# A change to a kernel

A Trainium2 kernel in raw Bass. Each change is traced through the code before it is run; then its result is given, and at the end why.

## The inputs

From the reference program:

~~~python
kernel_name = 'mk_conv_attn_hybrid_d2_conv_nchw512_r2_d289b2'
~~~

The reference program's inputs, by name, type and shape:

~~~text
x: float32 [8, 256, 32, 32]
L0_conv_norm_w: float32 [256]
L0_conv_norm_b: float32 [256]
L0_conv_qkv_w: float32 [768, 256]
L0_conv_qkv_b: float32 [768]
L0_conv_proj_w: float32 [256, 256]
L0_conv_proj_b: float32 [256]
L1_attn_W_K: float32 [256, 256]
L1_attn_b_K: float32 [256]
L1_attn_W_Q: float32 [256, 256]
L1_attn_b_Q: float32 [256]
L1_attn_W_V: float32 [256, 256]
L1_attn_b_V: float32 [256]
L1_attn_W_O: float32 [256, 256]
L1_attn_b_O: float32 [256]
L1_ffn_expert_sel: float32 [32, 256]
L1_ffn_keys: float32 [32, 256, 64]
L1_ffn_values: float32 [32, 64, 256]
~~~

## The kernel

This version passes the check below. Parts that the changes do not touch are left out, as marked.

~~~python
from contextlib import ExitStack
import numpy as np
import concourse.bass as bass
from concourse import mybir
ACT = mybir.ActivationFunctionType
ALU = mybir.AluOpType
AX_X = mybir.AxisListType.X
F32 = mybir.dt.float32
F32R = mybir.dt.float32r
BF16 = mybir.dt.bfloat16
P = 128
HALF = 512
HEADS_PER_GROUP = 4
MASKED = -1.0e30
def spread(main, side):
    out, done = [], 0
    for n, step in enumerate(main):
        out.append(step)
        upto = len(side) * (n + 1) // len(main)
        out += side[done:upto]
        done = upto
    return out
def rows_later(steps, by=2):
    out, held = [], []
    for s in steps:
        if s[0] == "row":
            held.append([s, by])
            continue
        out.append(s)
        for h in held:
            h[1] -= 1
        out += [h[0] for h in held if h[1] == 0]
        held = [h for h in held if h[1] > 0]
    return out + [h[0] for h in held]
class Steps:
    def __init__(self, tiles, halves, channel_tiles, expert_tiles):
        self.tiles, self.halves, self.groups, self.experts = tiles, halves, channel_tiles, expert_tiles
    def qk(self, st, g, halves=None):
        out = []
        for hf in range(self.halves) if halves is None else halves:
            out += [("qk", st, g, "q", hf), ("qk", st, g, "k", hf), ("stack", st, g, hf)]
        return out
    def v(self, st):
        return [("v", st, n) for n in range(self.tiles // 2)]
    def top(self, st, g, hf):
        per_half = self.tiles // self.halves
        out = []
        for j in range(HEADS_PER_GROUP):
            out += [("top", st, g, j, i) for i in range(per_half * hf, per_half * (hf + 1))] + [("row", st, g, j, hf)]
        return out
    def mix(self, st, g, hf, wide):
        last = self.tiles // self.halves * (hf + 1) if st else self.tiles
        return [("mix", st, g, hf, k, wide) for k in range(last)]
    def out(self, st, hf):
        return [("out", st, hf, ct) for ct in range(self.groups)]
    def first(self):
        return [("stats",), ("gn",), ("split", 0), ("split", 1)] + self.qk(0, 0) + self.v(0)[:2]
    def experts_of(self, tops):
        ups = [("up", hf, j) for hf in range(self.halves) for j in range(self.experts)]
        steps = spread(ups, tops) if tops else ups
        at = steps.index(("up", 0, self.experts - 1)) + 1
        behind = at + 2 if tops else at
        return steps[:at] + [("lower", 0)] + steps[at:behind] + [("down", 0)] + steps[behind:] + [("lower", 1)]
    def batch(self, experts):
        tops = rows_later(self.top(0, 0, 0) + self.top(0, 0, 1) + self.top(0, 1, 0) + self.top(0, 1, 1))
        if experts:
            steps = self.qk(0, 1, [0]) + [("logits",)] + self.v(0)[2:] + self.qk(0, 1, [1]) + [("inputs",)]
            steps += tops[:3] + [("turn",)] + tops[3:10] + self.experts_of(tops[10:])
        else:
            steps = self.v(0)[2:] + self.qk(0, 1) + tops
        a, b, c, d = (self.mix(0, g, hf, True) for hf in (0, 1) for g in (0, 1))
        steps += a[:1] + ([("down", 1)] if experts else []) + a[1:] + b[:1] + [("norm", 0, 0, 0), b[1], ("div", 0, 0, 0), b[2], ("fin", 0, 0, 0)] + b[3:]
        steps += c[:1] + [("norm", 0, 1, 0), c[1], ("div", 0, 1, 0), c[2], ("fin", 0, 1, 0), c[3]] + self.out(0, 0)
        steps += [c[4], ("lna", 0, 0), c[5], ("lnb", 0, 0), c[6], c[7], ("parts", 0)]
        steps += d[:1] + [("norm", 0, 0, 1), d[1]] + self.qk(1, 0, [0]) + [("div", 0, 0, 1), d[2], ("fin", 0, 0, 1)]
        t = rows_later(self.top(1, 0, 0))
        steps += d[3:5] + spread(d[5:8] + self.v(1)[:2], t)
        e, f, g, h = (self.mix(1, g, hf, hf == g) for hf in (0, 1) for g in (0, 1))
        t = rows_later(self.top(1, 1, 0))
        steps += e[:1] + [("norm", 0, 1, 1)] + self.qk(1, 1, [0]) + [("div", 0, 1, 1), e[1], e[2], ("fin", 0, 1, 1)]
        steps += [e[3]] + t[:3] + self.out(0, 1) + t[3:8] + [("lna", 0, 1)] + t[8:]
        steps += f[:1] + [("norm", 1, 0, 0), ("lnb", 0, 1), f[1], f[2], ("parts", 1), ("div", 1, 0, 0)]
        steps += self.qk(1, 0, [1]) + [("fin", 1, 0, 0)] + self.v(1)[2:]
        steps += spread([f[3]] + self.qk(1, 1, [1]), rows_later(self.top(1, 0, 1)))
        m = [g[1], ("div", 1, 1, 0), g[2], ("fin", 1, 1, 0)] + g[3:]
        t = rows_later(self.top(1, 1, 1))
        steps += g[:1] + [("norm", 1, 1, 0)] + spread(m[:-1], t[:-1]) + [m[-1], t[-1]]
        steps += h[:1] + [("norm", 1, 0, 1), h[1], ("div", 1, 0, 1), h[2], ("fin", 1, 0, 1), ("stats",), h[3]]
        steps += self.out(1, 0) + [("gn",), h[4], ("lna", 1, 0), h[5], ("split", 0), ("lnb", 1, 0), h[6], h[7]]
        steps += [("norm", 1, 1, 1), ("div", 1, 1, 1)] + self.qk(0, 0, [0]) + [("fin", 1, 1, 1)] + self.v(0)[:2]
        steps += self.out(1, 1)
        steps += [("split", 1), ("lna", 1, 1)] + self.qk(0, 0, [1]) + [("lnb", 1, 1)]
        return steps
    def last(self):
        return [("logits",), ("inputs",), ("turn",)] + self.experts_of([]) + [("down", 1)]
LINKS = {"stats": 3, "gn": 8, "div": 2, "lna": 1, "lnb": 5, "logits": 5}
N_CONSTS = 15
def events(steps):
    kinds = {}
    def add(kind, key):
        kinds.setdefault(kind, {})[key] = len(kinds.get(kind, {})) + 1
    turn = {"one": 0, "two": 0}
    def use(bank, key):
        add(f"{bank}{turn[bank] % 2}", key)
        turn[bank] += 1
    for s in steps:
        kind = s[0]
        add(kind, s)
        if kind in ("gn", "qk", "v", "out", "lna", "lnb", "logits", "turn", "up"):
            use("one", s)
        if kind == "mix":
            for n in range(2 if s[5] else HEADS_PER_GROUP):
                use("two" if s[5] else "one", s + (n,))
        if kind in ("top", "row"):
            use("two", s)
        if kind in ("norm", "down"):
            add("acc", s)
        if kind in ("split", "parts", "inputs"):
            add("acts", s)
        if kind == "stack":
            add(f"stacks{s[2]}{s[3]}", s[:3])
        for n in range(LINKS.get(kind, 0)):
            add("link", s + (n,))
    return kinds
def kernel_body(nc: bass.Bass, x, mats, vecs, norm_wb, sel_t, experts, out, w_dram):
    B, C, T = x.shape
    E = sel_t.shape[2]
    H = experts.shape[0] * P // E
    CT = C // P
    NH = T // HALF
    TT = T // P
    PH = HALF // P
    G = HEADS_PER_GROUP
    HD = P // G
    MID = 3 * HD
    ET = E * H // P
    EPT = P // H
    RING = 4
    SCALE = float(HD) ** -0.5
    NORM_GROUP = C // 32
    STACK = 16 * 3
    assert NH == 2 and ET * NH % RING == 0 and 4 * C == T
    plan = Steps(TT, NH, CT, ET)
    SECTIONS = {"first": plan.first(), "head": plan.batch(False), "body": plan.batch(True), "last": plan.last()}
    EVENTS = {name: events(steps) for name, steps in SECTIONS.items()}
    BEFORE = {"first": [], "head": ["first"], "body": ["first", "head"], "last": ["first", "head"]}
    class Section:
        def __init__(self, name, it=None):
            self.name, self.it = name, it
            self.steps, self.no = SECTIONS[name], EVENTS[name]
        def total(self, name, kind):
            return len(EVENTS[name].get(kind, {}))
        def value(self, kind, n, each=1):
            n += sum(self.total(b, kind) for b in BEFORE[self.name])
            if self.name == "body":
                return ((self.it - 1) * self.total("body", kind) + n) * each
            if self.name == "last":
                return ((B - 1) * self.total("body", kind) + n) * each
            return n * each
        def any(self, kind, n):
            value = n + sum(self.total(b, kind) for b in BEFORE[self.name])
            return value + ((B - 1) * self.total("body", kind) if self.name == "last" else 0) > 0
        def bank(self, u):
            return next((b, self.no[b][u]) for b in ("one0", "one1", "two0", "two1") if u in self.no.get(b, {}))
    def cols(st, i):
        return P * (i + 1) if st else T
    def first(st, hf, k):
        return max(0, P * (k - PH * hf)) if st else 0
    def last_tile(st, hf):
        return (PH * (hf + 1) if st else TT) - 1
    def last_mix(sec, s):
        _, st, g, hf = s
        return next(m for m in sec.no["mix"] if m[1:5] == (st, g, hf, last_tile(st, hf)))
    def half(hf):
        return slice(HALF * hf, HALF * hf + HALF)
    with ExitStack() as ctx:
        def sb(name, shape, dt=F32):
            return ctx.enter_context(nc.sbuf_tensor(name, shape, dt))
        def sem(name):
            return ctx.enter_context(nc.semaphore(name))
        w_hi = sb("w_hi", [P, 8, CT, C], F32R)
        w_lo = sb("w_lo", [P, 8, CT, C], F32R)
        bias = sb("bias", [P, 8, CT])
        gnw = sb("gnw", [P, 2, CT])
        sel_w = sb("sel_w", [P, CT, E])
# ... lines 186 to 191 left out
        block_w = sb("block_w", [P, P])
        ones32 = sb("ones32", [P, HD])
        x_in = sb("x_in", [P, CT, T])
        x_res = sb("x_res", [P, CT, T])
        xt = sb("xt", [P, CT, HALF])
        xn = sb("xn", [P, CT, T])
        act_hi = sb("act_hi", [P, CT, T], F32R)
# ... lines 199 to 201 left out
        q_st, k_st = stacks[:, 0, :, :, :], stacks[:, 1, :, :, :]
        v_sb = sb("v_sb", [P, TT, C])
        probs = sb("probs", [P, 2, G, HALF])
        squares = sb("squares", [P, CT, HALF])
        tops = sb("tops", [P, G, TT], BF16)
        rsum = sb("rsum", [P, HALF])
        o_sb = sb("o_sb", [P, HALF])
        var_sb = sb("var_sb", [P, HALF])
        rstd = sb("rstd", [P, HALF])
        st6 = sb("st6", [P, CT, NH, 6])
        mv = sb("mv", [P, CT, 2])
        small = sb("small", [P, 8, CT, 2])
        expert_sb = sb("expert_sb", [P, RING, CT * P + C])
        pad_sel = sb("pad_sel", [P, TT, E + 8])
        top8 = sb("top8", [P, TT, 8])
        w_turn = sb("w_turn", [P, NH, P])
        rtmp = squares[:, 0, :]
        w_tok = squares[:, 0, 0:TT * E].rearrange("p (i e) -> p i e", e=E)
        rest = squares[:, 1, 0:TT * (E + 8)].rearrange("p (i e) -> p i e", e=E + 8)
        gated = probs[:, 0, :, :]
        keys_parts = nat[:, 0, :].rearrange("p (r c) -> p r c", r=4)
        vals_parts = nat[:, 1, :].rearrange("p (r c) -> p r c", r=4)
        gated_hi = nat[:, 2, :].rearrange("p (r t) -> p r t", r=2)
        gated_lo = nat[:, 3, :].rearrange("p (r t) -> p r t", r=2)
        gate_bc = probs[:, 1, :, :]
        ps_two = ctx.enter_context(nc.psum_tensor("ps_two", [P, 2, T], F32))
        ps_one = ctx.enter_context(nc.psum_tensor("ps_one", [P, 2, HALF], F32))
        ps_acc = ctx.enter_context(nc.psum_tensor("ps_acc", [P, 2, HALF], F32))
        passed = sem("passed")
        passed_too = sem("passed_too")
        consts = sem("consts")
        fills = sem("fills")
        weights_in = sem("weights_in")
        weights_hi = sem("weights_hi")
        weights_lo = sem("weights_lo")
        x_loaded = sem("x_loaded")
        bank_full = {b: sem(f"{b}_full") for b in ("one0", "one1", "two0", "two1")}
        bank_read = {b: sem(f"{b}_read") for b in ("one0", "one1", "two0", "two1")}
# ... lines 240 to 245 left out
        xt_ready = sem("xt_ready")
        logged = sem("logged")
        inverse = sem("inverse")
        ln_root = sem("ln_root")
        xn_ready = sem("xn_ready")
        acts_hi = sem("acts_hi")
        acts_lo = sem("acts_lo")
        nat_hi_ready = sem("nat_hi_ready")
        stacked = [[[sem(f"stacked{g}_{hf}_{j}") for j in range(G)] for hf in range(NH)] for g in range(CT)]
        v_ready = sem("v_ready")
        row_ready = sem("row_ready")
        mixed = sem("mixed")
        acc_read = sem("acc_read")
        out_read = sem("out_read")
        att_ready = sem("att_ready")
        att_hi = sem("att_hi")
        att_lo = sem("att_lo")
        squared = sem("squared")
        gates = sem("gates")
        gates_out = sem("gates_out")
        gate_in = [sem(f"gate_in{n}") for n in range(RING)]
        expert_in = [sem(f"expert_in{n}") for n in range(RING)]
        keys_up = sem("keys_up")
        keys_down = sem("keys_down")
        vals_up = sem("vals_up")
# ... lines 271 to 275 left out
        def f(ap):
            return ap.bitcast(F32)
        def run(eng, emit):
            emit(Section("first"), None)
            emit(Section("head"), 0)
            with eng.Fori(1, B) as it:
                emit(Section("body", it), it)
            emit(Section("last"), B)
        block = ctx.enter_context(nc.Block())
        @block.sync
        def _(sp):
            sp.dma_start(x_in[:, :, :], x[0].rearrange("(k p) t -> p k t", p=P)).then_inc(x_loaded, 16)
            sp.dma_start(probs[:, :, :, :].rearrange("p a g t -> p (a g t)"),
                         mats.rearrange("p m k c -> p (m k c)")).then_inc(weights_in, 16)
            sp.dma_start(bias[:, :, :], vecs).then_inc(weights_in, 16)
            sp.dma_start(gnw[:, :, :], norm_wb).then_inc(weights_in, 16)
            sp.dma_start(sel_w[:, :, :], sel_t).then_inc(weights_in, 16)
            def emit(sec, it):
                def hold(semaphore, kind, n, each=1):
                    sp.wait_ge(semaphore, sec.value(kind, n, each))
                    sp.sem_inc(passed, 1)
                def read(u):
                    b, n = sec.bank(u)
                    hold(bank_read[b], b, n)
# ... lines 300 to 332 left out
            last = Section("last")
            sp.wait_ge(gates_out, last.value("turn", 1, 16 * TT))
            for hf in range(NH):
                sp.wait_ge(stored[hf], last.value("turn", 1, 16))
        @block.gpsimd
        def _(pool):
# ... lines 339 to 344 left out
            pool.memset(mean_w[:], 1.0 / C).then_inc(consts, 1)
            pool.memset(ones32[:], 1.0).then_inc(consts, 1)
            pool.wait_ge(consts, 8)
            for m, value in ((ident, 1.0), (ident_bf, 1.0), (minus_bf, -1.0)):
# ... lines 349 to 362 left out
            def emit(sec, it):
                def hold(semaphore, kind, n, each=1):
                    pool.wait_ge(semaphore, sec.value(kind, n, each))
                    pool.sem_inc(passed_too, 1)
                def load_expert(m):
                    pool.dma_start(expert_sb[:, m % RING, :], experts[m % ET]).then_inc(expert_in[m % RING], 16)
                def load_gates(m):
                    hf, j = divmod(m, ET)
                    row = w_dram[EPT * j:EPT * j + EPT, half(hf)]
                    pool.dma_start(gate_bc[:, m % RING, :],
                                   bass.AP(row.tensor, row.offset, [[T, EPT], [0, H], [1, HALF]])
                                   ).then_inc(gate_in[m % RING], 16)
                def lower(m, upper_parts, parts, c, lowered):
                    pool.wait_ge(upper_parts, sec.value("up", m + 1))
                    pool.tensor_tensor(parts[:, 2 + m % 2, :], expert_sb[:, m % RING, c:c + C],
                                       f(parts[:, m % 2, :]), ALU.subtract).then_inc(lowered, 1)
# ... lines 379 to 407 left out
        def _(pe):
            def split(acc, lhs, rhs, start, stop):
                (lh, ll), (rh, rl) = lhs, rhs
                pe.matmul(acc, lh, rh, start=start, stop=False)
                pe.matmul(acc, lh, rl, start=False, stop=False)
                return pe.matmul(acc, ll, rh, start=False, stop=stop)
            def parts(m, k, lo, hi):
                return w_hi[:, m, k, lo:hi], w_lo[:, m, k, lo:hi]
            def expert(both, m, n):
                return both[:, m % 2, P * n:P * n + P], both[:, 2 + m % 2, P * n:P * n + P]
            def acts(k, lo, hi):
                return act_hi[:, k, lo:hi], act_lo[:, k, lo:hi]
            def emit(sec, it):
                def bank(u):
                    b, n = sec.bank(u)
                    if sec.any(b, n - 1):
                        pe.wait_ge(bank_read[b], sec.value(b, n - 1))
                    return (ps_one if b[:3] == "one" else ps_two)[:, int(b[3]), :]
                def filled(mm, u):
                    mm.then_inc(bank_full[sec.bank(u)[0]], 1)
                def read(u):
                    b, n = sec.bank(u)
                    pe.wait_ge(bank_read[b], sec.value(b, n))
                def maxima(s):
                    _, st, g, j, hf = s
                    u = ("top", st, g, j, PH * hf + PH - 1)
                    others = [("top", st, g, j, i) for i in range(PH * hf, PH * hf + PH - 1)]
                    others = [o for o in others if sec.bank(o)[0] != sec.bank(u)[0]]
                    return others[-1:] + [u]
                def times_values(s):
                    _, st, g, hf, k, wide = s
                    a = first(st, hf, k)
                    n = 2 if wide else G
                    read(s + (n - 2,))
                    read(s + (n - 1,))
                    if k == 0:
                        if g == 0:
                            pe.wait_ge(v_ready, sec.value("v", sec.no["v"][("v", st, (last_tile(st, hf) - 1) // 2)]))
                        if sec.any("acc", sec.no["acc"][("norm", st, g, hf)] - 1):
                            pe.wait_ge(acc_read, sec.value("acc", sec.no["acc"][("norm", st, g, hf)] - 1))
                        if sec.any("norm", sec.no["norm"][("norm", st, g, hf)] - 1):
                            pe.wait_ge(out_read, sec.value("norm", sec.no["norm"][("norm", st, g, hf)] - 1))
                    for j in range(G):
                        c = P * g + HD * j
                        pe.matmul(ps_acc[HD * j:HD * j + HD, 0, a:HALF], v_sb[:, k, c:c + HD],
                                  probs[:, sec.no["mix"][s] % 2, j, a:HALF],
                                  start=(k == 0), stop=(k == last_tile(st, hf)))
                def sums(s):
                    _, st, g, hf, k, _ = s
                    a = first(st, hf, k)
                    for j in range(G):
                        mm = pe.matmul(ps_acc[HD * j:HD * j + HD, 1, a:HALF], ones32[:],
                                       probs[:, sec.no["mix"][s] % 2, j, a:HALF],
                                       start=(k == 0), stop=(k == last_tile(st, hf)))
                    mm.then_inc(mixed, 1)
                def times_down(hf, j):
                    m = hf * ET + j
                    pe.wait_ge(gated_down, sec.value("up", m + 1))
                    pe.wait_ge(vals_down, sec.value("up", m + 1))
                    if j == 0:
                        pe.wait_ge(acc_read, sec.value("acc", sec.no["acc"][("down", hf)] - 1))
                    for ct in range(CT):
                        mm = split(ps_acc[:, ct, :], expert(vals_parts, m, ct), (gated_hi[:, m % 2, :], gated_lo[:, m % 2, :]),
                                   j == 0, j == ET - 1)
                    mm.then_inc(downed, 1)
                for s in sec.steps:
                    kind = s[0]
                    if kind == "gn":
                        pe.wait_ge(gn_stats, sec.value("gn", sec.no["gn"][s]))
                        filled(pe.matmul(bank(s)[:, 0:2 * CT], block_w[:],
                                         small[:, 0, :, :].rearrange("p k s -> p (k s)"),
                                         start=True, stop=True), s)
                    elif kind == "qk":
                        _, st, g, w, hf = s
                        key = ("parts", hf) if st else ("split", hf)
                        if g == 0:
                            pe.wait_ge(acts_lo, sec.value("acts", sec.no["acts"][key]))
                        acc = bank(s)
                        m = 4 * st + "qk".index(w)
                        for k in range(CT):
                            mm = split(acc, parts(m, k, P * g, P * g + P),
                                       acts(k, HALF * hf, HALF * hf + HALF), k == 0, k == CT - 1)
                        filled(mm, s)
                    elif kind == "v":
                        _, st, n = s
# ... lines 493 to 499 left out
                    elif kind == "top":
# ... lines 501 to 507 left out
                        for c0 in range(0, n_keys, HALF):
# ... lines 509 to 512 left out
                            if diag:
                                mm = pe.matmul(acc[:, c1 - P:c1], ident_bf[:], mask_qk[:], start=False, stop=True)
                        filled(mm, s)
                    elif kind == "row":
                        _, st, g, j, hf = s
                        for u in maxima(s):
                            if sec.bank(u)[0] != sec.bank(s)[0]:
                                read(u)
                        acc = bank(s)
                        for i in range(PH * hf, PH * hf + PH):
                            mm = pe.matmul(acc[MID:MID + 1, P * i:P * i + P], tops[:, j, i:i + 1], minus_bf[:],
                                           start=True, stop=True)
                        filled(mm, s)
                    elif kind == "mix":
                        _, st, g, hf, k, wide = s
                        if k == 0:
                            pe.wait_ge(row_ready, sec.value("row", sec.no["row"][("row", st, g, G - 1, hf)]))
                        a = first(st, hf, k)
                        diag = st == 1 and k >= PH * hf
                        per = 2 if wide else 1
                        for n in range(G // per):
                            if n == G // per // 2 and k > 0:
                                times_values(("mix", st, g, hf, k - 1, wide))
                            u = s + (n,)
                            acc = bank(u)
                            for j in range(per * n, per * n + per):
                                at = acc[:, HALF * (j % per):HALF * (j % per) + HALF]
                                mm = pe.matmul(at[:, a:HALF], k_st[0:MID + 1, g, j, P * k:P * k + P],
                                               q_st[0:MID + 1, g, j, HALF * hf + a:HALF * hf + HALF],
                                               start=True, stop=not diag)
                                if diag:
                                    mm = pe.matmul(at[:, a:a + P], ident_bf[:], mask_kq[:], start=False, stop=True)
                            filled(mm, u)
                        if k > 0:
                            sums(("mix", st, g, hf, k - 1, wide))
                    elif kind == "norm":
                        _, st, g, hf = s
                        times_values(last_mix(sec, s))
                        sums(last_mix(sec, s))
                    elif kind == "out":
                        _, st, hf, ct = s
                        pe.wait_ge(att_lo, sec.value("fin", sec.no["fin"][("fin", st, CT - 1, hf)]))
                        acc = bank(s)
                        for k in range(CT):
                            mm = split(acc, parts(4 * st + 3, k, P * ct, P * ct + P),
                                       acts(k, HALF * hf, HALF * hf + HALF), k == 0, k == CT - 1)
                        filled(mm, s)
                    elif kind == "lna":
                        _, ln, hf = s
                        for ct in range(CT):
                            read(("out", ln, hf, ct))
                        acc = bank(s)
                        for k in range(CT):
                            mm = pe.matmul(acc, mean_w[:], x_res[:, k, half(hf)], start=(k == 0), stop=(k == CT - 1))
                        filled(mm, s)
                    elif kind == "lnb":
                        pe.wait_ge(squared, sec.value("lnb", sec.no["lnb"][s]))
                        acc = bank(s)
                        for k in range(CT):
                            mm = pe.matmul(acc, mean_w[:], squares[:, k, :], start=(k == 0), stop=(k == CT - 1))
                        filled(mm, s)
                    elif kind == "logits":
                        pe.wait_ge(xn_ready, sec.value("lnb", 0))
# ... lines 576 to 610 left out
        def _(act):
            act.preload_act_table_set("natural_log_exp_and_others")
            staged = probs[:, :, :, :].rearrange("p a g t -> p (a g t)")
            act.wait_ge(weights_in, 64)
            act.copy(w_hi[:, :, :, :].rearrange("p m k c -> p (m k c)"), staged).then_inc(weights_hi, 1)
            act.wait_ge(weights_lo, 1)
            def emit(sec, it):
                def full(u):
                    b, n = sec.bank(u)
                    act.wait_ge(bank_full[b], sec.value(b, n))
                    return (ps_one if b[:3] == "one" else ps_two)[:, int(b[3]), :]
                def read(u):
                    b, n = sec.bank(u)
                    act.wait_ge(bank_read[b], sec.value(b, n))
                def done(ins, u):
                    ins.then_inc(bank_read[sec.bank(u)[0]], 1)
                def logarithms():
                    return sec.value("gn", gn_seen) + sec.value("lnb", lnb_seen) + sec.value("div", div_seen)
                def inverse_root(out_, var, ready):
                    act.activation(out_, var, ACT.Ln).then_inc(logged, 1)
                    act.wait_ge(logged, logarithms())
                    act.activation(out_, out_, ACT.Exp, scale=-0.5).then_inc(ready, 1)
                def upper_keys(m):
                    r = m % RING
                    act.wait_ge(expert_in[r], (sec.value("turn", 0) * (NH * ET // RING) + m // RING + 1) * 16)
                    act.copy(keys_parts[:, m % 2, :], expert_sb[:, r, 0:C]).then_inc(keys_up, 1)
                gn_seen = lnb_seen = div_seen = 0
                for s in sec.steps:
                    kind = s[0]
                    if kind == "gn":
                        gn_seen += 1
                        act.wait_ge(gn_var, sec.value("gn", gn_seen))
                        inverse_root(small[:, 5, :, 0], small[:, 4, :, 0], gn_root)
                    elif kind == "split":
                        hf = s[1]
                        act.wait_ge(xt_ready, sec.value("split", sec.no["split"][s]))
                        if sec.name != "first":
                            read(("out", 1, hf, CT - 1))
                        act.copy(act_hi[:, :, half(hf)], xt[:, :, :]).then_inc(acts_hi, 1)
                    elif kind == "qk":
                        _, st, g, w, hf = s
                        acc = full(s)
                        if w == "q":
                            other = 1 - g
                            n = {(0, 0): 2, (0, 1): 0, (1, 0): 1, (1, 1): 1}[(st, g)] if sec.name != "first" else 0
                            for j in range(G):
                                if sec.any(f"stacks{other}{hf}", n):
                                    act.wait_ge(stacked[other][hf][j], sec.value(f"stacks{other}{hf}", n, STACK))
                        m = 4 * st + "qk".index(w)
                        act.activation(nat[:, 2 * "qk".index(w), half(hf)], acc, ACT.Identity,
                                       bias=bias[:, m, g:g + 1]).then_inc(nat_hi_ready, 1)
                    elif kind == "v":
                        _, st, n = s
                        done(act.copy(v_sb[:, 2 * n:2 * n + 2, :].rearrange("p i c -> p (i c)"), full(s)), s)
                        b, number = sec.bank(s)
                        act.wait_ge(bank_read[b], sec.value(b, number))
# ... lines 667 to 669 left out
                        b, n = sec.bank(s)
                        full(s)
                        done(act.copy(q_st[MID:MID + 1, g, j, half(hf)],
                                      ps_two[MID:MID + 1, int(b[3]), half(hf)]), s)
                        act.wait_ge(bank_read[b], sec.value(b, n))
                        act.sem_inc(row_ready, 1)
                    elif kind == "mix":
                        _, st, g, hf, k, wide = s
                        a = first(st, hf, k)
                        n = sec.no["mix"][s]
                        if sec.any("mix", n - 2):
                            act.wait_ge(mixed, sec.value("mix", n - 2))
                        if n <= 2 and sec.name == "body":
                            act.wait_ge(acc_read, sec.value("acc", sec.no["acc"][("down", NH - 1)]))
                        per = 2 if wide else 1
                        for i in range(G // per):
                            acc = full(s + (i,)).rearrange("p (g t) -> p g t", g=per)
                            done(act.activation(probs[:, n % 2, per * i:per * i + per, a:HALF], acc[:, :, a:HALF],
                                                ACT.Exp, scale=SCALE), s + (i,))
                    elif kind == "norm":
                        _, st, g, hf = s
                        act.wait_ge(mixed, sec.value("mix", sec.no["mix"][last_mix(sec, s)]))
                        if sec.any("norm", sec.no["norm"][s] - 1):
                            act.wait_ge(att_ready, sec.value("div", sec.no["norm"][s] - 1))
                        act.copy(o_sb[:], ps_acc[:, 0, :]).then_inc(out_read, 1)
                    elif kind == "div":
                        _, st, g, hf = s
                        if sec.any("lnb", lnb_seen):
                            act.wait_ge(xn_ready, sec.value("lnb", lnb_seen))
                        div_seen += 1
                        act.wait_ge(acc_read, sec.value("acc", sec.no["acc"][("norm",) + s[1:]]))
                        act.activation(rstd[:], rsum[:], ACT.Ln).then_inc(logged, 1)
                        act.wait_ge(logged, logarithms())
                        act.activation(rstd[:], rstd[:], ACT.Exp, scale=-1.0).then_inc(inverse, 1)
                    elif kind == "fin":
                        _, st, g, hf = s
                        act.wait_ge(att_ready, sec.value("div", sec.no["norm"][("norm",) + s[1:]]))
                        act.activation(act_hi[:, g, half(hf)], rsum[:], ACT.Identity,
                                       bias=bias[:, 4 * st + 2, g:g + 1]).then_inc(att_hi, 1)
                    elif kind == "lna":
                        _, ln, hf = s
                        read(s)
                        n = lnb_seen
                        if sec.any("lnb", n):
                            act.wait_ge(squared_read, sec.value("lnb", n))
                        act.activation(squares[:, :, :], xn[:, :, half(hf)], ACT.Square).then_inc(squared, 1)
                    elif kind == "lnb":
# ... lines 717 to 719 left out
                        if sec.any("lnb", lnb_seen - 1):
                            act.wait_ge(xn_ready, sec.value("lnb", lnb_seen - 1))
                        act.wait_ge(att_ready, sec.value("div", div_seen))
                        inverse_root(rstd[:], var_sb[:], ln_root)
                    elif kind == "parts":
# ... lines 725 to 739 left out
                    elif kind == "up":
# ... lines 741 to 747 left out
                        act.copy(gated_hi[:, m % 2, :], gated[:, m % RING, :]).then_inc(gated_up, 1)
                        act.copy(vals_parts[:, m % 2, :], expert_sb[:, m % RING, C:2 * C]).then_inc(vals_up, 1)
                    elif kind == "logits":
                        done(act.activation(w_tok, full(s)[:, 0:TT * E].rearrange("p (i e) -> p i e", e=E),
# ... lines 752 to 754 left out
        def _(dve):
# ... lines 756 to 766 left out
            def emit(sec, it):
                def full(u):
                    b, n = sec.bank(u)
                    dve.wait_ge(bank_full[b], sec.value(b, n))
                    return (ps_one if b[:3] == "one" else ps_two)[:, int(b[3]), :]
                def read(u):
                    b, n = sec.bank(u)
                    dve.wait_ge(bank_read[b], sec.value(b, n))
                def done(ins, u):
                    ins.then_inc(bank_read[sec.bank(u)[0]], 1)
                def lower(m):
                    dve.wait_ge(gated_up, sec.value("up", m + 1))
                    dve.tensor_tensor(gated_lo[:, m % 2, :], gated[:, m % RING, :], f(gated_hi[:, m % 2, :]), ALU.subtract).then_inc(gated_down, 1)
                links = [0]
                def link(ins):
                    links[0] += 1
                    ins.then_inc(linked, 1)
                    dve.wait_ge(linked, sec.value("link", links[0]))
                def refine(y, var, tmp):
                    link(dve.tensor_tensor(tmp, var, y, ALU.mult))
                    link(dve.tensor_tensor(tmp, tmp, y, ALU.mult))
                    link(dve.tensor_scalar(tmp, tmp, -0.5, 1.5, ALU.mult, ALU.add))
                    link(dve.tensor_tensor(y, y, tmp, ALU.mult))
                for s in sec.steps:
                    kind = s[0]
                    if kind == "stats":
# ... lines 793 to 803 left out
                        dve.tensor_tensor(small[:, 0, :, 1], small[:, 1, :, 0], mv[:, :, 1],
                                          ALU.add).then_inc(gn_stats, 1)
                    elif kind == "gn":
                        n = sec.no["gn"][s]
# ... lines 808 to 813 left out
                        dve.tensor_scalar(small[:, 4, :, 0], small[:, 3, :, 1], 1e-5, None,
                                          ALU.add).then_inc(gn_var, 1)
                        dve.wait_ge(gn_root, sec.value("gn", n))
                        refine(small[:, 5, :, 0], small[:, 4, :, 0], small[:, 5, :, 1])
# ... lines 818 to 825 left out
                    elif kind == "split":
                        hf = s[1]
                        n = sec.no["split"][s]
                        if sec.any("acts", sec.no["acts"][s] - 1):
                            dve.wait_ge(acts_lo, sec.value("acts", sec.no["acts"][s] - 1))
                        for k in range(CT):
                            ins = dve.tensor_scalar(xt[:, k, :], x_in[:, k, half(hf)], small[:, 6, k, 0:1],
                                                    small[:, 7, k, 0:1], ALU.mult, ALU.add)
                        ins.then_inc(xt_ready, 1)
                        dve.wait_ge(xt_ready, sec.value("split", n))
# ... lines 836 to 838 left out
                    elif kind == "qk":
                        _, st, g, w, hf = s
                        m, n = 4 * st + "qk".index(w), 2 * "qk".index(w)
                        acc = full(s)
                        dve.wait_ge(nat_hi_ready, sec.value("qk", sec.no["qk"][s]))
                        done(dve.scalar_tensor_tensor(out=nat[:, n + 1, half(hf)], in0=acc, scalar=bias[:, m, g:g + 1],
                                                      in1=f(nat[:, n, half(hf)]), op0=ALU.add,
                                                      op1=ALU.subtract), s)
                    elif kind == "top":
                        _, st, g, j, i = s
                        acc = full(s)
                        if i % PH == 0:
                            if sec.any("row", sec.no["row"][("row", st, g, j, i // PH)] - G):
                                dve.wait_ge(row_ready, sec.value("row", sec.no["row"][("row", st, g, j, i // PH)] - G))
                        done(dve.reduce_max(tops[:, j, i:i + 1], acc[:, 0:cols(st, i)], AX_X), s)
                    elif kind == "norm":
                        _, st, g, hf = s
                        dve.wait_ge(mixed, sec.value("mix", sec.no["mix"][last_mix(sec, s)]))
                        if sec.any("fin", sec.no["norm"][s] - 1):
                            dve.wait_ge(att_lo, sec.value("fin", sec.no["norm"][s] - 1))
                        dve.tensor_copy(rsum[:], ps_acc[:, 1, :]).then_inc(acc_read, 1)
                    elif kind == "div":
                        _, st, g, hf = s
                        dve.wait_ge(inverse, sec.value("div", sec.no["div"][s]))
                        link(dve.tensor_tensor(rsum[:], rsum[:], rstd[:], ALU.mult))
                        link(dve.scalar_tensor_tensor(out=rsum[:], in0=rsum[:], scalar=-2.0, in1=rstd[:],
                                                      op0=ALU.add, op1=ALU.mult))
                        dve.wait_ge(out_read, sec.value("div", sec.no["div"][s]))
                        dve.scalar_tensor_tensor(out=rsum[:], in0=o_sb[:], scalar=-1.0, in1=rsum[:],
                                                 op0=ALU.mult, op1=ALU.mult).then_inc(att_ready, 1)
                    elif kind == "fin":
                        _, st, g, hf = s
                        n = sec.no["fin"][s]
                        dve.wait_ge(att_ready, sec.value("div", n))
                        dve.wait_ge(att_hi, sec.value("fin", n))
                        dve.scalar_tensor_tensor(out=act_lo[:, g, half(hf)], in0=rsum[:],
                                                 scalar=bias[:, 4 * st + 2, g:g + 1],
                                                 in1=f(act_hi[:, g, half(hf)]),
                                                 op0=ALU.add, op1=ALU.subtract).then_inc(att_lo, 1)
                    elif kind == "out":
                        _, st, hf, ct = s
                        acc = full(s)
                        before = x_res if st else x_in
                        if st == 0 and sec.name == "body":
                            dve.wait_ge(stored[hf], sec.value("turn", 1, 16))
                        done(dve.scalar_tensor_tensor(out=x_res[:, ct, half(hf)], in0=acc,
                                                      scalar=bias[:, 4 * st + 3, ct:ct + 1],
                                                      in1=before[:, ct, half(hf)], op0=ALU.add, op1=ALU.add), s)
                    elif kind == "lna":
                        _, ln, hf = s
# ... lines 889 to 942 left out
                    elif kind == "down":
# ... lines 944 to 946 left out
                        dve.tensor_tensor(x_res[:, 1, half(hf)], ps_acc[:, 1, :], x_res[:, 1, half(hf)],
                                          ALU.add).then_inc(acc_read, 1)
                assert links[0] == len(sec.no.get("link", {})), (sec.name, links[0])
            run(dve, emit)
def next_batch(it, batches):
    return it + 1 if isinstance(it, int) else (it + 1) % batches
def kernel(**inputs):
# ... lines 954 to 957 left out
    T = Hh * Ww
    CT = C // P
# ... lines 960 to 968 left out
    E, _, H = keys.shape
    ET = E * H // P
    def by_partition(m):
        return np.moveaxis(m.reshape(m.shape[:-1] + (CT, P)), -1, 0)
# ... lines 973 to 984 left out
    args = [nc.dram_tensor(n, v.shape, mybir.dt.from_np(v.dtype), kind="ExternalInput").ap()
            for n, v in arrays.items()]
    out = nc.dram_tensor("out_dram", (B, C, T), F32, kind="ExternalOutput").ap()
    w_dram = nc.dram_tensor("gates_dram", (E, T), F32, kind="Internal").ap()
# ... lines 989 to 992 left out
~~~

## The check

Each version is built for the chip and then run in the instruction-level simulator with its race detector on. The run must end, and the outputs must be finite and agree with the reference within bounds. A version can fail by a data race, a semaphore race, a deadlock, NaN or inf, wrong values, a read of memory that it has not written, or a refusal by the build. The simulator fills memory that was never written with NaN and refuses most reads of bytes that still belong to an earlier tile.

## Change 1, to the kernel above

~~~diff
--- before.py
+++ after.py
@@ -95,6 +95,8 @@
         return [("logits",), ("inputs",), ("turn",)] + self.experts_of([]) + [("down", 1)]
 LINKS = {"stats": 3, "gn": 8, "div": 2, "lna": 1, "lnb": 5, "logits": 5}
 N_CONSTS = 15
+def added_up(s):
+    return s[1] == 0 and s[4] < 7
 def events(steps):
     kinds = {}
     def add(kind, key):
@@ -115,6 +117,8 @@
             use("two", s)
         if kind in ("norm", "down"):
             add("acc", s)
+        if kind == "mix" and added_up(s):
+            add("add", s)
         if kind in ("split", "parts", "inputs"):
             add("acts", s)
         if kind == "stack":
@@ -168,9 +172,11 @@
         return max(0, P * (k - PH * hf)) if st else 0
     def last_tile(st, hf):
         return (PH * (hf + 1) if st else TT) - 1
+    def mix_at(sec, st, g, hf, k):
+        return next(m for m in sec.no["mix"] if m[1:5] == (st, g, hf, k))
     def last_mix(sec, s):
         _, st, g, hf = s
-        return next(m for m in sec.no["mix"] if m[1:5] == (st, g, hf, last_tile(st, hf)))
+        return mix_at(sec, st, g, hf, last_tile(st, hf))
     def half(hf):
         return slice(HALF * hf, HALF * hf + HALF)
     with ExitStack() as ctx:
@@ -224,6 +230,7 @@
         gated_hi = nat[:, 2, :].rearrange("p (r t) -> p r t", r=2)
         gated_lo = nat[:, 3, :].rearrange("p (r t) -> p r t", r=2)
         gate_bc = probs[:, 1, :, :]
+        psums = expert_sb[:, :, :]
         ps_two = ctx.enter_context(nc.psum_tensor("ps_two", [P, 2, T], F32))
         ps_one = ctx.enter_context(nc.psum_tensor("ps_one", [P, 2, HALF], F32))
         ps_acc = ctx.enter_context(nc.psum_tensor("ps_acc", [P, 2, HALF], F32))
@@ -255,6 +262,7 @@
         v_ready = sem("v_ready")
         row_ready = sem("row_ready")
         mixed = sem("mixed")
+        added = sem("added")
         acc_read = sem("acc_read")
         out_read = sem("out_read")
         att_ready = sem("att_ready")
@@ -449,16 +457,24 @@
                             pe.wait_ge(out_read, sec.value("norm", sec.no["norm"][("norm", st, g, hf)] - 1))
                     for j in range(G):
                         c = P * g + HD * j
-                        pe.matmul(ps_acc[HD * j:HD * j + HD, 0, a:HALF], v_sb[:, k, c:c + HD],
-                                  probs[:, sec.no["mix"][s] % 2, j, a:HALF],
-                                  start=(k == 0), stop=(k == last_tile(st, hf)))
+                        mm = pe.matmul(ps_acc[HD * j:HD * j + HD, 0, a:HALF], v_sb[:, k, c:c + HD],
+                                       probs[:, sec.no["mix"][s] % 2, j, a:HALF],
+                                       start=(k == 0), stop=(k == last_tile(st, hf)))
+                    if added_up(s):
+                        mm.then_inc(mixed, 1)
                 def sums(s):
                     _, st, g, hf, k, _ = s
                     a = first(st, hf, k)
+                    last = k == last_tile(st, hf)
                     for j in range(G):
                         mm = pe.matmul(ps_acc[HD * j:HD * j + HD, 1, a:HALF], ones32[:],
                                        probs[:, sec.no["mix"][s] % 2, j, a:HALF],
-                                       start=(k == 0), stop=(k == last_tile(st, hf)))
+                                       start=(k == 0 or st == 0), stop=last and st == 1)
+                    if st == 0:
+                        pe.wait_ge(added, sec.value("add", sec.no["add"][mix_at(sec, st, g, hf, k - 1)]))
+                        for j in range(G):
+                            mm = pe.matmul(ps_acc[HD * j:HD * j + HD, 1, :], ones32[:], psums[:, j, :],
+                                           start=False, stop=True)
                     mm.then_inc(mixed, 1)
                 def times_down(hf, j):
                     m = hf * ET + j
@@ -543,7 +559,7 @@
                                 if diag:
                                     mm = pe.matmul(at[:, a:a + P], ident_bf[:], mask_kq[:], start=False, stop=True)
                             filled(mm, u)
-                        if k > 0:
+                        if k > 0 and not added_up(("mix", st, g, hf, k - 1, wide)):
                             sums(("mix", st, g, hf, k - 1, wide))
                     elif kind == "norm":
                         _, st, g, hf = s
@@ -635,6 +651,7 @@
                     act.wait_ge(expert_in[r], (sec.value("turn", 0) * (NH * ET // RING) + m // RING + 1) * 16)
                     act.copy(keys_parts[:, m % 2, :], expert_sb[:, r, 0:C]).then_inc(keys_up, 1)
                 gn_seen = lnb_seen = div_seen = 0
+                adds_seen = []
                 for s in sec.steps:
                     kind = s[0]
                     if kind == "gn":
@@ -679,6 +696,9 @@
                         n = sec.no["mix"][s]
                         if sec.any("mix", n - 2):
                             act.wait_ge(mixed, sec.value("mix", n - 2))
+                        if len(adds_seen) > 1 and sec.any("add", adds_seen[-2]):
+                            act.wait_ge(added, sec.value("add", adds_seen[-2]))
+                        adds_seen.append(sec.no["add"].get(s, adds_seen[-1] if adds_seen else 0))
                         if n <= 2 and sec.name == "body":
                             act.wait_ge(acc_read, sec.value("acc", sec.no["acc"][("down", NH - 1)]))
                         per = 2 if wide else 1
@@ -851,6 +871,18 @@
                             if sec.any("row", sec.no["row"][("row", st, g, j, i // PH)] - G):
                                 dve.wait_ge(row_ready, sec.value("row", sec.no["row"][("row", st, g, j, i // PH)] - G))
                         done(dve.reduce_max(tops[:, j, i:i + 1], acc[:, 0:cols(st, i)], AX_X), s)
+                    elif kind == "mix" and added_up(s):
+                        _, st, g, hf, k, wide = s
+                        n = sec.no["add"][s]
+                        for u in range(2 if wide else G):
+                            read(s + (u,))
+                        if k == 0:
+                            if sec.any("mix", sec.no["mix"][s] - 1):
+                                dve.wait_ge(mixed, sec.value("mix", sec.no["mix"][s] - 1))
+                            dve.tensor_copy(psums, probs[:, sec.no["mix"][s] % 2, :, :]).then_inc(added, 1)
+                        else:
+                            dve.wait_ge(added, sec.value("add", n - 1))
+                            dve.tensor_tensor(psums, psums, probs[:, sec.no["mix"][s] % 2, :, :], ALU.add).then_inc(added, 1)
                     elif kind == "norm":
                         _, st, g, hf = s
                         dve.wait_ge(mixed, sec.value("mix", sec.no["mix"][last_mix(sec, s)]))
~~~

### Trace

1. The diff, hunk by hunk.
 - `added_up(s)` selects stage 0 mixes with k < 7. `events` gains a kind "add".
 - `mix_at` is factored out of `last_mix`.
 - `psums = expert_sb[:, :, :]` is a new name over the expert ring. `added` is a new semaphore.
 - PE: `times_values` increments `mixed` for added mixes. `sums` for st == 0 runs only at k = 7, waits `added`, and accumulates `psums` into ps_acc bank index 1.
 - PE mix: `sums` is skipped where the previous k was added.
 - ACT mix: a new wait on `added` before `probs` is rewritten.
 - DVE mix: a new branch that waits on bank_read and `mixed`, then copies or adds `probs` into `psums` and increments `added`.

2. Shapes. NH == 2 gives T = 1024, and 4 * C == T gives C = 256, CT = 2, TT = 8, G = 4, HD = 32. `expert_sb` is [128, 4, 256 + 256] = [128, 4, 512], the shape of one `probs` slot [128, 4, 512]. A matmul on `psums[:, j, :]` has 512 fp32 columns, one PSUM bank. The DVE operands are SBUF fp32 and start at the same partition. All operands are legal and no SBUF is added.

3. Index of k. A mix tuple is ("mix", st, g, hf, k, wide), so s[1] is st and s[4] is k. Seven adds occur per (g, hf), with four groups, so 28 "add" events per batch. The DVE increments `added` once for each. The counts agree.

4. PSUM flags at k = 7, st = 0. For each j, `start=(k == 0 or st == 0)` is true, then `psums` comes with start False. Does one head's start clear another's bits? The outputs start at partitions 0, 32, 64 and 96; the Trainium skill's PSUM page says a first matmul clears bits over its bank and only the quadrants it writes. Each head has its own quadrant, a = 0 covers all 512 columns, and both loops accumulate on the same bytes. The arithmetic is the sum over k = 0..6 plus k = 7. It closes.

5. `mixed` counts. For k = 0..6, `times_values` increments once and `sums` is not called. For k = 7, `added_up` is false and the `sums` inside "norm" increments once. Stage 1 stays at one per mix from `sums`. One per mix is preserved.

6. Rewriting `probs`. ACT at mix n overwrites slot n % 2, last used by mix n - 2 or, for the body's first two mixes, by the experts (`gated`, `gate_bc`). It waits `mixed` for n - 2 and `added` for `adds_seen[-2]`, read before the append, so it is the entry of mix n - 2. Trip 3 of the head (a[2]) waits added >= 1, which is a[0]'s. Trip 9 (b[0]) waits added >= 7. At a section's start the previous mixes are stage 1 and are not read by the DVE. It closes.

7. Rewriting `psums` at b[0], head. The DVE waits `mixed` >= 8, which is a[7], incremented by PE in "norm" 0,0,0 after it reads `psums`. Does that tie with the DVE's own "norm" step, which follows b[0]? PE there needs acc_read >= 0 earlier norms and `added` >= 7, both met before. ACT's b[0] needs mixed >= 7 and added >= 7, both met. The DVE proceeds, then does its "norm". No cycle in the head at this point.
   At c[0] the same pattern holds: PE's `times_values` for b[7] has k = 7 and waits on no acc_read, and `added` 14 is done by the DVE at b[6]. The middle trips close.

8. The body's first trip. The step order is `steps += a[:1] + ([("down", 1)] if experts else []) + a[1:]`, so the DVE meets a[0] before ("down", 1). At a[0], st = 0 and k = 0, so the new branch runs:
   `for u in range(2 if wide else G): read(s + (u,))`.
   a is wide, so it waits bank_read for units 0 and 1 of a[0]. Who increments those? ACT, by `done(act.activation(probs[...]), s + (i,))` in its mix step.

9. What does ACT need before those activations? n = `sec.no["mix"][s]` = 1 and the section is body, so
   `if n <= 2 and sec.name == "body": act.wait_ge(acc_read, sec.value("acc", sec.no["acc"][("down", NH - 1)]))`.
   The "acc" count in the head is 8 (2 stages, 2 groups, 2 halves). In the body ("down", 0) is 1 and ("down", 1) is 2. For it = 1 the value is 0 + 8 + 2 = 10.

10. Who brings `acc_read` to 10? The head's norms on the DVE give 8. ("down", 0) on the DVE gives 9. The tenth is the DVE's ("down", 1), `dve.tensor_tensor(x_res[:, 1, half(hf)], ps_acc[:, 1, :], ...).then_inc(acc_read, 1)`, which stands after a[0] in the DVE's stream. Could another increment fill in? PE's own waits use the same one per acc event, and the only other printed increment is the DVE's in "norm", later still. An extra increment in lines 944-946 would contradict those waits.

11. Could the bank_read wait pass on an earlier value? `read` asks for the exact number of a[0]'s unit in its bank, and only the reader of that unit increments it, in order. Both values need ACT's activations. So the DVE at a[0] waits on ACT, ACT waits on acc_read 10, and acc_read 10 waits on the DVE's next step. In the passing code the DVE had no mix step and went straight on to "down". The head has no "down" and its ACT wait is skipped, so the head runs through; the first body iteration stops.

12. The `expert_sb` alias. Pool DMA writes the ring in `load_expert`, and ACT and Pool read it. Where the loads are issued and on which waits lies in the omitted lines 379-407, so an early fetch racing with `psums` in the head cannot be established. No printed new wait orders Pool against the DVE's `psums` writes or PE's reads, which leaves a race possible.

13. Weighing. The cycle of steps 8-11 holds on every schedule once the body loop runs, `Fori(1, B)` with B above 1. The race through the ring depends on unseen lines, though it could surface earlier, during the head, if Pool fetches ahead. The forecast is a hang in the first body iteration: the DVE at the first mix, ACT at acc_read.

Verdict before the run: it deadlocks (chance of passing: 3 in 100).

### Result

The version deadlocked.

~~~text
DeadlockException: Deadlock detected!
simulate(): machine quiescent with 9 timeline(s) still parked — deadlock:
  Core 0: DVE waits for ACT, ACT waits for DVE.
  The program has branches, so an instruction said to be still to come may never run.
  Core 0: DVE is stuck at I-11037 (EventSemaphore, just before kernel.py:882): two0_read (Sem114) is 164 and must be >= 165. ACT I-7731 (TensorCopy, kernel.py:689) adds 1 on each pass of its loop, and ACT is stuck in that loop at I-8175; 123 more instructions would add to it.
  Core 0: ACT is stuck at I-8175 (RegisterAlu, just before kernel.py:707): acc_read (Sem150) is 9 and must be >= 10. DVE I-10752 (TensorTensor, kernel.py:979) adds 1 on each pass of its loop, and DVE is stuck in that loop at I-11037; 11 more instructions would add to it.
  Core 0: SP is stuck at I-315 (EventSemaphore, just before kernel.py:338): acc_read (Sem150) is 9 and must be >= 10. DVE I-10752 (TensorTensor, kernel.py:979) adds 1 on each pass of its loop, and DVE is stuck in that loop at I-11037; 11 more instructions would add to it.
  Core 0: PE is stuck at I-4403 (Matmult, kernel.py:556): two0_read (Sem114) is 164 and must be >= 165. ACT I-7731 (TensorCopy, kernel.py:689) adds 1 on each pass of its loop, and ACT is stuck in that loop at I-8175; 123 more instructions would add to it.
  Core 0: PL is stuck at I-534 (EventSemaphore, just before kernel.py:376): acc_read (Sem150) is 9 and must be >= 18. DVE I-10752 (Tens
~~~

## Trying a fix

Steps 8 to 11 of the trace found this cycle: DVE waits for `two0_read` 165 (at 164), ACT for `acc_read` 10 (at 9), whose increment is the DVE's `("down", 1)` at line 979. This repair puts that increment before the first add, on the DVE alone.

~~~diff
--- before.py
+++ after.py
@@ -808,5 +808,9 @@
                     link(dve.tensor_scalar(tmp, tmp, -0.5, 1.5, ALU.mult, ALU.add))
                     link(dve.tensor_tensor(y, y, tmp, ALU.mult))
-                for s in sec.steps:
+                steps = list(sec.steps)
+                if sec.name == "body":
+                    at = steps.index(("down", NH - 1))
+                    steps.insert(at - 1, steps.pop(at))
+                for s in steps:
                     kind = s[0]
                     if kind == "stats":
~~~

The DVE now finishes `("down", 1)` before it waits for a[0], so `acc_read` reaches 10 and ACT can run. Event numbers stay as they are, and PE keeps a[0] ahead of its down matmuls. That wait chain also places the first `psums` write after the batch's expert reads. The cut Pool line waits for `acc_read` 18, the end of this batch's norms, which likely keeps the next ring loads away from `psums`; left-out load waits remain the risk. Chance of passing: 85 in 100.

The patched version passed the check.

The run confirms that completing `("down", 1)` first in the DVE's body stream removes the cycle; the patched version was not run on a chip. PE and ACT keep their order, and every add stays. The patch adds no wait, and the DVE's a[0] add had to come after that increment in any case. The forecast's claims about expert reads and ring loads partly rest on left-out lines; no race appeared.

## Why change 1 failed

An engine cannot pass a wait to reach the later instruction that would satisfy it. The rule comes from the code and the message. The first kernel has the same step order and the same ACT wait. It was safe because the DVE did nothing at a mix step and went straight to "down". The Trainium skill's page on debugging hangs lists unsatisfiable semaphore waits as a cause of hangs, so a chip would hang too (not run).

The trace in hindsight. The forecast of the trace was right, and steps 8 to 11 decided it.

Step 7 has a slip: "PE there needs acc_read >= 0 earlier norms". PE's norm step calls `times_values` at k = 7, and the acc_read wait stands under `if k == 0:`, so there is no such wait. The conclusion of that step is unaffected.

Step 12 rested on left-out lines. The race that it left possible did not appear: the patched version keeps the `psums` alias over `expert_sb`, and the race detector accepted it. Pool's wait at the end of the batch's norms likely orders the next loads of the ring after the uses of `psums`. Step 10 also touched left-out lines, and the message bears it out.

To carry over. When a step kind gains work on an engine that used to skip it, check each new wait against the semaphores that the awaited engine itself needs, directly or through other engines, and see whether any of their increments stands later in the first engine's own stream, section by section.
